# A change to a kernel

A Trainium2 kernel in raw Bass. Each change is traced through the code before it is run; then its result is given, and at the end why.

## The inputs

From the reference program:

~~~python
kernel_name = 'mk_decoder_preln_d1_seqx_r8_fc4bb7'
~~~

The reference program's inputs, by name, type and shape:

~~~text
x: float32 [32, 128, 128]
ctx_1024: float32 [32, 77, 128]
L0_attn_Wq: float32 [128, 128]
L0_attn_bq: float32 [128]
L0_attn_Wk: float32 [128, 128]
L0_attn_bk: float32 [128]
L0_attn_Wv: float32 [128, 128]
L0_attn_bv: float32 [128]
L0_attn_Wo: float32 [128, 128]
L0_attn_bo: float32 [128]
L0_attn_m: float32 [16]
L0_xattn_fm_w: float32 [8, 8]
L0_xattn_fm_b: float32 [8]
L0_xattn_fc_w: float32 [128, 256]
L0_xattn_fc_b: float32 [128]
L0_ffn_router_w: float32 [16, 128]
L0_ffn_gate_up_proj: float32 [16, 128, 256]
L0_ffn_down_proj: float32 [16, 128, 128]
L0_ffn_shared_gate_w: float32 [512, 128]
L0_ffn_shared_up_w: float32 [512, 128]
L0_ffn_shared_down_w: float32 [128, 512]
~~~

## The kernel

This version passes the check below. Parts that the changes do not touch are left out, as marked.

~~~python
import math
from contextlib import ExitStack
import concourse.bass as bass
from concourse import mybir
ALU = mybir.AluOpType
ACT = mybir.ActivationFunctionType
AX = mybir.AxisListType
F32 = mybir.dt.float32
BF16 = mybir.dt.bfloat16
I32 = mybir.dt.int32
U32 = mybir.dt.uint32
P = 128
HEADS, HD = 16, 8
EX = 2 * HD
HALF = HEADS // 2
LN_EPS, L2_EPS = 1e-5, 1e-12
PARTS = 3
Q_PART = (0, 0, 0, 1, 1, 2)
K_PART = (0, 1, 2, 0, 1, 0)
Q_RUNS = ((0, 0, 3), (3, 1, 2), (5, 2, 1))
K_RUNS = ((0, 0, 3), (3, 0, 2), (5, 0, 1))
ROWS = len(Q_PART) * EX
SHIFT_ROWS = ROWS + PARTS
def decoder_layer(nc, t, out):
    B, S, D = t["x"].shape
    KEYS = t["ctx_1024"].shape[1]
    EXPERTS, _, FF3 = t["expert_w"].shape
    FF = FF3 // 3
    SF = t["shared_gateT"].shape[1]
    CH = SF // P
    TOK = B * S
    JP = 4
    NG = B // JP
    GT = JP * S
    JK = JP * KEYS
    JA = 2
    NA = B // JA
    NBUF = 4
    RING = 8
    TILES = TOK // P + EXPERTS
    SLOTS = TILES * P
    ROW = D + 4
    assert S == D == P and FF == P and HEADS * HD == D and GT == 512
    SCORE_SCALE = float(D) ** -0.5
    UNITS = ((0, 6), (6, 11), (11, 16))
    with ExitStack() as ctx:
        def sb(name, shape, dt=F32):
            return ctx.enter_context(nc.sbuf_tensor(name, shape, dt))
        def arena(name, size):
            start = nc.sbuf_base
            ctx.enter_context(nc.sbuf_tensor(name, [P, size // 4], F32))
            def phase():
                at = [start]
                def place(n, shape, dt=F32):
                    tile = nc.alloc_sbuf_tensor_at(n, shape, dt, offset=at[0])
                    words = 1
                    for d in shape[1:]:
                        words *= d
                    at[0] += -(-words * mybir.dt.size(dt) // 32) * 32
                    assert at[0] <= start + size, (n, at[0] - start)
                    return tile
                return place
            return phase
        def sem(name):
            return ctx.enter_context(nc.semaphore(name))
        bank = [ctx.enter_context(nc.psum_tensor(f"bank{i}", [P, 512], F32)) for i in range(8)]
        qparts = nc.dram_tensor("qparts", (PARTS, EX, HEADS, TOK), BF16).ap()
        kparts = nc.dram_tensor("kparts", (PARTS, EX, HEADS, B * KEYS), BF16).ap()
        sorted_in = nc.dram_tensor("sorted_in", (SLOTS, ROW), F32).ap()
        routed = nc.dram_tensor("routed", (TOK + SLOTS, D), F32).ap()
        ident = sb("ident_s", [P, P])
# ... lines 72 to 76 left out
        before = sb("before_b", [P, P], BF16)
# ... lines 78 to 89 left out
        map_b = sb("map_b", [P, 2])
        fcw = sb("fcw", [P, 2, D])
        fcb = sb("fcb", [P, D])
# ... lines 93 to 97 left out
        eps_p = sb("eps_p", [P, 1])
        carrier_p = sb("carrier_p", [P, 1])
        carrier = sb("carrier", [P, 1])
        xs = sb("xs", [P, B, D])
# ... lines 102 to 119 left out
            s[n] = sem(n)
        x_in = [sem(f"x_in{i}") for i in range(2)]
        c_in = [sem(f"c_in{i}") for i in range(2)]
        q_in = [sem(f"q_in{i}") for i in range(NBUF)]
        k_in = [sem(f"k_in{i}") for i in range(NBUF)]
        m_in = [sem(f"m_in{i}") for i in range(NBUF)]
        q_sent = [sem(f"q_sent{i}") for i in range(2)]
        k_sent = [sem(f"k_sent{i}") for i in range(2)]
        t_in = [sem(f"t_in{i}") for i in range(RING)]
        t_out = [sem(f"t_out{i}") for i in range(RING)]
        y_in = [sem(f"y_in{i}") for i in range(2)]
        def seqs(tile, g, n=JP):
            return tile[:, bass.ds(g * n, n)]
        def is_first(g):
            return isinstance(g, int) and g == 0
        def wait_on_copy(v, semaphore, value):
            v.wait_ge(semaphore, value)
            v.tensor_copy(carrier[:], eps[:])
        CONSTS = [(ident, "ident"), (headmask, "headmask"), (signs, "signs"), (signcol, "signcol"),
                  (before_f, "before"), (expert_no, "expert_no"), (tile_no, "tile_no"), (token_no, "token_no"), (slot_no, "slot_no"),
# ... lines 140 to 142 left out
        ROWS_BCAST = [(bqkv[:, 0:D], "L0_attn_bq"), (bqkv[:, D:2 * D], "L0_attn_bk"),
                      (bqkv[:, 2 * D:3 * D], "L0_attn_bv"), (bo[:], "L0_attn_bo"), (fcb[:], "L0_xattn_fc_b")]
        LATE = [(fcw, "fc_wT"), (rw, "router_wT"), (sg, "shared_gateT"), (su, "shared_upT"), (sd, "shared_downT")]
        def ap_of(a):
            return a if isinstance(a, bass.AP) else a[:]
        def sp_phase0(sp):
            sp.dma_start(xs[:, 0:JP], x_seq(0)).then_inc(x_in[0], 16)
            for dst, name in CONSTS:
                sp.dma_start(ap_of(dst), t[name]).then_inc(s["const_in"], 16)
            for dst, name in ROWS_BCAST:
                sp.dma_start(dst, t[name].rearrange("(o f) -> o f", o=1).broadcast_to([P, D])).then_inc(s["const_in"], 16)
        N_CONST = 16 * (len(CONSTS) + len(ROWS_BCAST))
# ... lines 155 to 172 left out
        def x_seq(g):
            return t["x"][bass.ds(g * JP, JP)].rearrange("b p f -> p b f")
        qkv = [sb(f"qkv{i}", [P, JP, 3 * D]) for i in range(2)]
# ... lines 176 to 191 left out
        xn2 = [sb1(f"xn2_{i}", [P, JP, D]) for i in range(2)]
        def sp_phase1(sp):
            sp.dma_start(seqs(xs, 1), x_seq(1)).then_inc(x_in[1], 16)
            with sp.Fori(1, NG // 2) as g2:
                for par in range(2):
                    sp.wait_ge(x_in[par], g2 * 16)
                    sp.dma_start(seqs(xs, g2 * 2 + par), x_seq(g2 * 2 + par)).then_inc(x_in[par], 16)
        def loop1(eng, step):
            step((0, 0, 0), None, None)
            step((1, 1, 0), (0, 0, 0), None)
            with eng.Fori(0, NG // 2 - 1) as g2:
                step((g2 * 2 + 2, 0, g2 + 1), (g2 * 2 + 1, 1, g2), (g2 * 2, 0, g2))
                step((g2 * 2 + 3, 1, g2 + 1), (g2 * 2 + 2, 0, g2 + 1), (g2 * 2 + 1, 1, g2))
            step(None, (NG - 1, 1, NG // 2 - 1), (NG - 2, 0, NG // 2 - 1))
            step(None, None, (NG - 1, 1, NG // 2 - 1))
        def x_of(g, j):
            return xs[:, bass.ds(g * JP + j, 1)].rearrange("p o f -> p (o f)")
# ... lines 209 to 304 left out
        def pool_phase1(p):
            def step(front, middle, back):
                if middle:
                    g, par, _ = middle
                    p.wait_ge(s["rn1"], g + 1)
                    for j in range(JP):
                        qk = qkv[par][:, j, 0:2 * D].rearrange("p (h d) -> p h d", d=HD)
                        r = rn[:, j * 2 * HEADS:(j + 1) * 2 * HEADS].rearrange("p (h o) -> p h o", o=1).broadcast_to([P, 2 * HEADS, HD])
                        p.tensor_tensor(qk, qk, r, ALU.mult).then_inc(s["qkn1"], 1)
                if front:
                    g = front[0]
                    p.wait_ge(s["xn1"], g + 1)
                    p.tensor_tensor(seqs(xs, g), seqs(xs, g),
                                    bo[:].rearrange("p (o f) -> p o f", o=1).broadcast_to([P, JP, D]), ALU.add).then_inc(s["xb1"], 1)
            p.wait_ge(s["const_in"], N_CONST)
            loop1(p, step)
        def pe_phase1(pe):
            def step(front, middle, back):
# ... lines 323 to 350 left out
                if back:
                    g, par, _ = back
                    pe.wait_ge(s["xn2"], g + 1)
                    for j in range(JP):
                        i = pe.transpose(bank[0][:, j * P:(j + 1) * P], xn2[par][:, j], ident[:])
# ... lines 356 to 363 left out
            loop1(pe, step)
        sb2 = early()
        ctxT = sb2("ctxT_s", [P, JK])
        qf = [sb2(f"qf{i}", [P, GT]) for i in range(2)]
        kf = [sb2(f"kf{i}", [P, JK]) for i in range(2)]
        qpart = [sb2(f"qpart{i}", [P, PARTS, GT], BF16) for i in range(2)]
        kpart = [sb2(f"kpart{i}", [P, PARTS, JK], BF16) for i in range(2)]
        res_q = sb2("res_q", [P, GT])
        res_k = sb2("res_k", [P, JK])
        def loop2(eng, body):
            for par in range(2):
                body(par, par, 0)
            with eng.Fori(1, NG // 2) as g2:
                for par in range(2):
                    body(g2 * 2 + par, par, g2)
        def of_half(parts, a, hf, cols):
            return parts[a, :, hf * HALF:(hf + 1) * HALF, cols].rearrange("e h t -> h e t")
        def sp_phase2(sp):
            def ctx_load(g, par):
                sp.dma_start(ctx_s[par][:], t["ctx_1024"][bass.ds(g * JP, JP)].rearrange("b p f -> p b f")).then_inc(c_in[par], 16)
            for par in range(2):
                ctx_load(par, par)
            def body(g, par, g2):
                for hf in range(2):
                    sp.wait_ge(s["klo"], g * 2 + (hf + 1))
                    for a in range(PARTS):
                        sp.dma_start(of_half(kparts, a, hf, bass.ds(g * JK, JK)), kpart[hf][:, a]).then_inc(k_sent[hf], 16)
                for hf in range(2):
                    sp.wait_ge(s["qlo"], g * 2 + (hf + 1))
                    for a in range(PARTS):
                        sp.dma_start(of_half(qparts, a, hf, bass.ds(g * GT, GT)), qpart[hf][:, a]).then_inc(q_sent[hf], 16)
            with sp.Fori(0, NG // 2 - 1) as g2:
                for par in range(2):
                    body(g2 * 2 + par, par, g2)
                    sp.wait_ge(s["ctxTp"], g2 * 2 + (par + 1))
                    ctx_load(g2 * 2 + par + 2, par)
            for par in range(2):
                body(NG - 2 + par, par, NG // 2 - 1)
        def pe_phase2(pe):
            def body(g, par, g2):
                pe.wait_ge(c_in[par], g2 * 16 + 16)
                for j in range(JP):
                    i = pe.transpose(bank[0][:, j * KEYS:(j + 1) * KEYS], ctx_s[par][:, j], ident[0:KEYS, 0:KEYS])
                i.then_inc(s["ctxTp"], 1)
                pe.wait_ge(s["ctxT"], g + 1)
                for hf in range(2):
                    pe.matmul(bank[1 + hf][:, 0:JK], map_w[:, hf], ctxT[:], start=True, stop=True).then_inc(s["zkp"], 1)
                for hf in range(2):
                    pe.matmul(bank[3 + hf][:], map_w[:, hf], xT[:, bass.ds(g * GT, GT)],
                              start=True, stop=True).then_inc(s["zqp"], 1)
                pe.wait_ge(s["kf"], g * 2 + 2)
                for hf in range(2):
                    for j in range(JP):
                        i = pe.transpose(bank[5 + j // 2][0:KEYS, (j % 2) * 2 * P + hf * P:(j % 2) * 2 * P + (hf + 1) * P],
                                         kf[hf][:, j * KEYS:(j + 1) * KEYS], ident[:])
                i.then_inc(s["vp"], 1)
                pe.wait_ge(s["qf"], g * 2 + 2)
                pe.wait_ge(s["v_ready"], g * 2 + 2)
            pe.wait_ge(s["xT2"], NG)
            loop2(pe, body)
        def act_phase2(a):
            def body(g, par, g2):
                a.wait_ge(s["ctxTp"], g + 1)
                a.copy(ctxT[:], bank[0][:, 0:JK]).then_inc(s["ctxT"], 1)
                for hf in range(2):
                    a.wait_ge(s["zkp"], g * 2 + (hf + 1))
                    if hf == 0 and not is_first(g):
                        a.wait_ge(s["klo"], g * 2)
                    a.activation(kf[hf][:], bank[1 + hf][:, 0:JK], ACT.Exp, bias=map_b[:, 1:2]).then_inc(s["kf"], 1)
                for hf in range(2):
                    a.wait_ge(s["zqp"], g * 2 + (hf + 1))
                    if hf == 0 and not is_first(g):
                        a.wait_ge(s["qlo"], g * 2)
                    a.activation(qf[hf][:], bank[3 + hf][:], ACT.Exp, bias=map_b[:, 1:2]).then_inc(s["qf"], 1)
                a.wait_ge(s["vp"], g + 1)
                for jj in range(2):
                    a.copy(vals[:, bass.ds(g * JP + 2 * jj, 2), :, 0:EX],
                           bank[5 + jj][0:KEYS].rearrange("p (j h e) -> p j h e", j=2, e=EX)).then_inc(s["v_ready"], 1)
            a.wait_ge(s["map_ready"], 2)
            loop2(a, body)
        def dve_phase2(v):
            def split(g, hf, src, dst, sent, names, res):
                f, hi, rest, mid, lo = names
                n = g * 2 + hf
                v.wait_ge(s[f], n + 1)
                if not is_first(g):
                    v.wait_ge(sent, g * (16 * PARTS))
                v.tensor_copy(dst[:, 0], src).then_inc(s[hi], 1)
                v.wait_ge(s[hi], n + 1)
                v.tensor_tensor(res, src, dst[:, 0], ALU.subtract).then_inc(s[rest], 1)
                v.wait_ge(s[rest], n + 1)
                v.tensor_copy(dst[:, 1], res).then_inc(s[mid], 1)
                v.wait_ge(s[mid], n + 1)
                v.tensor_tensor(dst[:, 2], res, dst[:, 1], ALU.subtract).then_inc(s[lo], 1)
            def body(g, par, g2):
                for hf in range(2):
                    split(g, hf, kf[hf][:], kpart[hf], k_sent[hf], ("kf", "khi", "kres", "kmid", "klo"), res_k[:])
                for hf in range(2):
                    split(g, hf, qf[hf][:], qpart[hf], q_sent[hf], ("qf", "qhi", "qres", "qmid", "qlo"), res_q[:])
            loop2(v, body)
        late = arena("late", 72704)
        sb3 = late()
        qst = [sb3(f"qst{i}", [SHIFT_ROWS, HEADS, JA * S], BF16) for i in range(NBUF)]
        kst = [sb3(f"kst{i}", [SHIFT_ROWS, HEADS, JA * KEYS], BF16) for i in range(NBUF)]
        mx = sb3("mx", [P, JA, HEADS])
        mres = sb3("mres_s", [P, JA, HEADS])
        mpart = sb3("mpart", [P, JA, PARTS + 1, HEADS], BF16)
# ... lines 471 to 474 left out
        avn = sb3("avn_s", [P, HEADS, EX])
        avnT = sb3("avnT", [P, 2 * P])
        vcur = [sb3(f"vcur{i}", [KEYS, HEADS, EX + 1]) for i in range(2 * JA)]
        Q_LOADS, K_LOADS = 16 * len(Q_PART), 16 * len(K_RUNS)
        def loop3(eng, body, step_a):
            step_a(0, 0, 0)
            step_a(1, 1, 0)
            body(0, 0, 0)
            with eng.Fori(0, NA // NBUF - 1) as g4:
                for r in range(NBUF):
                    body(g4 * NBUF + (r + 1), (r + 1) % NBUF, g4 + (r + 1) // NBUF)
            for g in range(NA - NBUF + 1, NA):
                body(g, g % NBUF, g // NBUF)
        def is_last(g, n=0):
            return isinstance(g, int) and g >= NA - n
        def sp_phase3(sp):
            sp.wait_ge(s["filled"], 16)
            for hf in range(2):
                sp.wait_ge(q_sent[hf], NG * 16 * PARTS)
                sp.wait_ge(k_sent[hf], NG * 16 * PARTS)
            def load(g, r, gb):
                for at, part, n in Q_RUNS:
                    for i in range(n):
                        sp.dma_start(qst[r][(at + i) * EX:(at + i + 1) * EX], qparts[part, :, :, bass.ds(g * JA * S, JA * S)]).then_inc(q_in[r], 16)
                for at, part, n in K_RUNS:
                    sp.dma_start(kst[r][at * EX:(at + n) * EX],
                                 kparts[part:part + n, :, :, bass.ds(g * JA * KEYS, JA * KEYS)].rearrange("a e h t -> (a e) h t")).then_inc(k_in[r], 16)
            def shift(g, r):
                sp.wait_ge(s["mT"], g + 1)
                for j in range(JA):
                    at = j * (PARTS + 1) * HEADS
                    sp.dma_start(qst[r][ROWS:SHIFT_ROWS, :, j * S:(j + 1) * S], mT[r % 2][at:at + PARTS * HEADS]).then_inc(m_in[r], 16)
            load(0, 0, 0)
            load(1, 1, 0)
            load(2, 2, 0)
            def step_a(g, r, gb):
                if g == 0:
                    shift(g, r)
            def body(g, r, gb):
                if not is_last(g, 3):
                    if not (is_first(g)):
                        sp.wait_ge(s["bp"], g * (4 * JA))
                    load(g + 3, (r + 3) % NBUF, None)
                if not is_last(g, 1):
                    shift(g + 1, (r + 1) % NBUF)
            loop3(sp, body, step_a)
        def pe_phase3(pe):
            def scores(g, r, j, u):
                h0, h1 = UNITS[u]
                n = j * len(UNITS) + u
                if not (is_first(g) and n < 2):
                    pe.wait_ge(s["amax"], g * (len(UNITS) * JA) + (n - 1))
                for h in range(h0, h1):
                    i = pe.matmul(bank[n % 2][:, (h - h0) * KEYS:(h - h0 + 1) * KEYS],
                                  qst[r][0:ROWS, h, j * S:(j + 1) * S], kst[r][0:ROWS, h, j * KEYS:(j + 1) * KEYS],
                                  start=True, stop=True)
                i.then_inc(s["ap"], 1)
            def turn_shift(g):
                if not is_first(g):
                    pe.wait_ge(s["mT"], g)
                pe.wait_ge(s["mlo"], g + 1)
                pe.transpose(bank[5][:, 256:256 + S // 2].bitcast(BF16), mpart[:].rearrange("p j a h -> p (j a h)"),
                             ident_b[:]).then_inc(s["mTp"], 1)
            def step_a(g, r, gb):
                pe.wait_ge(q_in[r], gb * Q_LOADS + Q_LOADS)
                pe.wait_ge(k_in[r], gb * K_LOADS + K_LOADS)
                for j in range(JA):
                    for u in range(len(UNITS)):
                        scores(g, r, j, u)
                if g == 0:
                    turn_shift(g)
            def attend(g, r, j, tails, ahead):
                for u in range(5):
                    if u < 4:
                        n = j * 4 + u
                        if not (is_first(g) and n < 2):
                            pe.wait_ge(s["expd"], g * (4 * JA) + (n - 1))
                        for c in range(4):
                            h = 4 * u + c
                            i = pe.matmul(bank[2 + u % 2][0:KEYS, c * S:(c + 1) * S],
                                          kst[r][0:SHIFT_ROWS, h, j * KEYS:(j + 1) * KEYS],
                                          qst[r][0:SHIFT_ROWS, h, j * S:(j + 1) * S], start=True, stop=True)
                        i.then_inc(s["bp"], 1)
                    ahead(u)
                    if u == 1 and tails:
                        tails[0]()
                    if u > 0:
                        n = j * 4 + u - 1
                        pe.wait_ge(s["expd"], g * (4 * JA) + (n + 1))
                        if u == 1:
                            pe.wait_ge(s["v_cur"], g * JA + (j + 1))
                        if u == 1 and not (is_first(g) and j == 0):
                            pe.wait_ge(s["avs"], g * JA + j)
                        for c in range(4):
                            i = pe.matmul(bank[4][32 * c:32 * c + EX + 1, (u - 1) * P:u * P],
                                          av_lhs(g, r, j, 4 * (u - 1) + c), prob[(u - 1) % 2][:, c],
                                          start=True, stop=True)
                        i.then_inc(s["avp"], 1)
                    if u == 2 and tails:
                        tails[1]()
                    if u == 4 and tails:
                        tails[2]()
            def av_lhs(g, r, j, h):
                return vcur[(r % 2) * JA + j][:, h]
            def tail(g, j):
                def t1():
                    pe.wait_ge(s["avs"], g * JA + (j + 1))
                    for u in range(4):
                        i = pe.transpose(bank[6][:, u * P:(u + 1) * P], avs[:, u * P:(u + 1) * P], ident[:])
                    i.then_inc(s["tavp"], 1)
                def t2():
                    pe.wait_ge(s["avn"], g * JA + (j + 1))
                    for k in range(2):
                        i = pe.transpose(bank[7][:, k * P:(k + 1) * P], avn[:, k * HALF:(k + 1) * HALF].rearrange("p h e -> p (h e)"), ident[:])
                    i.then_inc(s["t2p"], 1)
                def t3():
                    pe.wait_ge(s["t2"], g * JA + (j + 1))
                    for k in range(2):
                        i = pe.matmul(bank[5][:, 0:D], avnT[:, k * P:(k + 1) * P], fcw[:, k], start=(k == 0), stop=(k == 1))
                    i.then_inc(s["fcp"], 1)
                return [t1, t2, t3]
            def body(g, r, gb):
                pe.wait_ge(m_in[r], gb * (16 * JA) + 16 * JA)
                first = is_first(g)
                more = not is_last(g, 2)
                rn_, gn = (r + 2) % NBUF, (gb if r < 2 else gb + 1)
                def ahead(j):
                    def f(u):
                        if j == 0 and u == 0 and more:
                            pe.wait_ge(q_in[rn_], gn * Q_LOADS + Q_LOADS)
                            pe.wait_ge(k_in[rn_], gn * K_LOADS + K_LOADS)
                        if j == 0 and u == 3 and not is_last(g, 1):
                            turn_shift(g + 1)
                        if more and u < len(UNITS):
                            scores(g + 2, rn_, j, u)
                    return f
                attend(g, r, 0, [] if first else tail(g - 1, 1), ahead(0))
                attend(g, r, 1, tail(g, 0), ahead(1))
            pe.wait_ge(s["ones_rows"], 2)
            pe.wait_ge(s["weights_in"], 16 * len(LATE))
            loop3(pe, body, step_a)
            for f in tail(NA - 1, 1):
                f()
        def dve_phase3(v):
            def step_a(g, r, gb):
                for n in range(3 * JA):
                    maxima(g, n)
                parts(g)
            def maxima(g, n):
                h0, h1 = UNITS[n % 3]
                v.wait_ge(s["ap"], g * (3 * JA) + (n + 1))
                v.tensor_reduce(mx[:, n // 3, h0:h1], bank[n % 2][:, 0:(h1 - h0) * KEYS].rearrange("p (h k) -> p h k", k=KEYS),
                                AX.X, ALU.max).then_inc(s["amax"], 1)
            def parts(g):
                v.wait_ge(s["amax"], g * (3 * JA) + 3 * JA)
                v.tensor_scalar(mx[:], mx[:], -1.0, None, ALU.mult).then_inc(s["neg"], 1)
                v.wait_ge(s["neg"], g + 1)
                v.tensor_copy(mpart[:, :, 0], mx[:]).then_inc(s["mhi"], 1)
                v.wait_ge(s["mhi"], g + 1)
                v.tensor_tensor(mres[:], mx[:], mpart[:, :, 0], ALU.subtract).then_inc(s["mres"], 1)
                v.wait_ge(s["mres"], g + 1)
                v.tensor_copy(mpart[:, :, 1], mres[:]).then_inc(s["mmid"], 1)
                v.wait_ge(s["mmid"], g + 1)
                v.tensor_tensor(mpart[:, :, 2], mres[:], mpart[:, :, 1], ALU.subtract).then_inc(s["mlo"], 1)
            def tail(g, j, stage):
                b = g * JA + j
                if stage == 1:
                    v.wait_ge(s["tavp"], b + 1)
                    av = bank[6][:].rearrange("p (h w) -> p h w", w=32)
                    v.reciprocal(rden[:], av[:, :, EX:EX + 1].rearrange("p h o -> p (h o)")).then_inc(s["rden"], 1)
                    v.wait_ge(s["rden"], b + 1)
                    v.tensor_tensor(avn[:], av[:, :, 0:EX], rden[:].rearrange("p (h o) -> p h o", o=1).broadcast_to([P, HEADS, EX]),
                                    ALU.mult).then_inc(s["avn"], 1)
                if stage == 2:
                    v.wait_ge(s["fcp"], b + 1)
                    x_b = xs[:, bass.ds(b, 1)].rearrange("p o f -> p (o f)")
                    v.tensor_tensor(x_b, bank[5][:, 0:D], x_b, ALU.add).then_inc(s["x2"], 1)
                    wait_on_copy(v, s["x2"], b + 1)
                    v.bn_stats(stats3[:, bass.ds(b, 1)].rearrange("p o f -> p (o f)"), x_b).then_inc(s["stat3"], 1)
            def body(g, r, gb):
                first = is_first(g)
                more = not is_last(g, 2)
                for j in range(JA):
                    back = None if (first and j == 0) else ((g - 1, 1) if j == 0 else (g, 0))
                    if more:
                        maxima(g + 2, j * 3)
                        maxima(g + 2, j * 3 + 1)
                    if back:
                        tail(*back, 1)
                    if more:
                        maxima(g + 2, j * 3 + 2)
                    v.wait_ge(s["avp"], g * (4 * JA) + (4 * j + 4))
                    v.tensor_copy(avs[:], bank[4][:]).then_inc(s["avs"], 1)
                    if back:
                        tail(*back, 2)
                if more:
                    parts(g + 2)
            v.wait_ge(s["filled"], 16)
            v.memset(mpart[:], 0.0)
            for k in range(2):
                v.memset(kst[2 * k][ROWS:SHIFT_ROWS], 1.0)
                v.memset(kst[2 * k + 1][ROWS:SHIFT_ROWS], 1.0).then_inc(s["ones_rows"], 1)
            v.wait_ge(s["xb2"], 1)
            loop3(v, body, step_a)
            tail(NA - 1, 1, 1)
            tail(NA - 1, 1, 2)
        def act_phase3(a):
            def copy_shift(g, r):
                a.wait_ge(s["mTp"], g + 1)
                a.copy(mT[r % 2][:], bank[5][:, 256:256 + S // 2].bitcast(BF16)).then_inc(s["mT"], 1)
            def step_a(g, r, gb):
                if g == 0:
                    copy_shift(g, r)
            def body(g, r, gb):
                first = is_first(g)
                for j in range(JA):
                    back = None if (first and j == 0) else (g * JA + j - 1)
                    for u in range(4):
                        n = j * 4 + u
                        a.wait_ge(s["bp"], g * (4 * JA) + (n + 1))
                        if not (first and n < 2):
                            a.wait_ge(s["avp"], g * (4 * JA) + (n - 1))
                        a.activation(prob[u % 2][:].rearrange("p c t -> p (c t)"), bank[2 + u % 2][0:KEYS], ACT.Exp,
                                     scale=SCORE_SCALE).then_inc(s["expd"], 1)
                        if j == 0 and u == 2 and not is_last(g, 1):
                            copy_shift(g + 1, (r + 1) % NBUF)
                        if u == 3 and back is not None:
                            a.wait_ge(s["t2p"], back + 1)
                            a.copy(avnT[:], bank[7][:, 0:2 * P]).then_inc(s["t2"], 1)
            loop3(a, body, step_a)
            a.wait_ge(s["t2p"], B)
            a.copy(avnT[:], bank[7][:, 0:2 * P]).then_inc(s["t2"], 1)
        def pool_phase3(p):
            p.wait_ge(s["xn2"], NG)
            p.tensor_tensor(xs[:], xs[:], fcb[:].rearrange("p (o f) -> p o f", o=1).broadcast_to([P, B, D]),
                            ALU.add).then_inc(s["xb2"], 1)
            p.wait_ge(s["v_ready"], 2 * NG)
            p.wait_ge(s["filled"], 16)
            def copy_values(b, k):
                p.tensor_copy(vcur[k][:], vals[:, bass.ds(b, 1)].rearrange("p o h e -> p (o h) e")).then_inc(s["v_cur"], 1)
            for b in range(2 * JA):
                copy_values(b, b)
            with p.Fori(1, B // (2 * JA)) as i:
                for k in range(2 * JA):
                    p.wait_ge(s["avp"], i * (4 * 2 * JA) + (4 * (k + 1) - 4 * 2 * JA))
                    copy_values(i * (2 * JA) + k, k)
        sb4 = late()
        N_LG = B * EXPERTS
# ... lines 723 to 756 left out
        def bc(ap, n):
            return ap.rearrange("p (m o) -> p m o", o=1).broadcast_to([P, ap.shape[1], n])
        def rep(ap, n):
            return ap.rearrange("p (o m) -> p o m", o=1).broadcast_to([P, n, ap.shape[1]])
# ... lines 761 to 855 left out
            def body(n, r, k):
                if not last_tile(n, 1):
                    mul(n + 1, (r + 1) % RING)
                leave(n, r, k)
# ... lines 860 to 864 left out
        BK_GATE, BK_UP, BK_DOWN = (0, 1), (2, 7), (3, 4)
        BK_LOGITS, BK_LG = (2, 5), 6
        BK_RANK, BK_COUNT = 5, 6
        SCALED = -(-B // (2 * CH - 1))
# ... lines 869 to 874 left out
        def last_tile(n, lead):
            return isinstance(n, int) and n >= TILES - lead
# ... lines 877 to 918 left out
            def body(n, r, k):
                if not last_tile(n, 2):
                    turned(n + 2, (r + 2) % RING)
                if not last_tile(n, 1):
                    gated(n + 1, (r + 1) % RING)
                if not (isinstance(n, int) and n < 2) and not last_tile(n, RING - 2):
                    load_rows(n + (RING - 2), (r + RING - 2) % RING)
# ... lines 926 to 936 left out
        def pool_phase4(p):
            p.wait_ge(s["x2"], B)
            p.memset(h_rows[:, :, D:ROW], 0.0).then_inc(s["rows"], 1)
            p.wait_ge(s["rows"], 1)
            p.tensor_copy(h_rows[:, :, D:D + 1].bitcast(I32).rearrange("p b o -> p (b o)"), token_no[:])
            for g in range(NG):
                p.wait_ge(s["xn3"], g + 1)
                p.tensor_copy(h_rows[:, g * JP:(g + 1) * JP, 0:D], xn[g % 2][:]).then_inc(s["h_kept"], 1)
            p.wait_ge(s["pos"], 1)
            p.wait_ge(s["rows"], 1 + B)
            p.wait_ge(s["filled"], 16)
            for b in range(B):
                p.indirect_dma_start(out=sorted_in, out_offset=bass.IndirectOffsetOnAxis(ap=pos[:, b:b + 1].bitcast(U32), axis=0),
                                     in_=h_rows[:, b], in_offset=None).then_inc(s["scat"], 16)
            def body(n, r, k):
                if not is_first(n):
                    p.wait_ge(s["carried"], n)
                p.wait_ge(s["ty"], n + 1)
                p.tensor_tensor(carrier_p[:], eps_p[:], eps_p[:], ALU.add).then_inc(s["carried"], 1)
                p.indirect_dma_start(out=routed, out_offset=bass.IndirectOffsetOnAxis(ap=t_no[r][:].bitcast(U32), axis=0),
                                     in_=t_y[r][:], in_offset=None).then_inc(t_out[r], 16)
            loop_tiles(p, body)
# ... lines 959 to 1011 left out
            def body(n, r, k):
                if not last_tile(n, 2):
                    turn(n + 2, (r + 2) % RING, k + (r + 2) // RING)
                if not last_tile(n, 1):
                    gate_up(n + 1, (r + 1) % RING)
                pe.wait_ge(s["tact"], n + 1)
                if not (isinstance(n, int) and n < 2):
                    pe.wait_ge(s["ty"], n - 1)
                pe.matmul(bank[4 + r % 2][:, 0:D], t_act[r % 2][:], t_w[r][:, 2 * FF:FF3], start=True, stop=True).then_inc(s["tyd"], 1)
# ... lines 1021 to 1025 left out
        def sp_phase4(sp):
            def load_ring(n0, again):
                expert = [sp.value_load(owner[0:1, bass.ds(n0 + r, 1)], min_val=0, max_val=EXPERTS - 1) for r in range(RING)]
                for r in range(RING):
                    if again:
                        sp.wait_ge(s["tyd"], n0 + (r + 1 - RING))
                    sp.dma_start(t_w[r][:], t["expert_w"][bass.ds(expert[r], 1)].rearrange("o h f -> (o h) f")).then_inc(t_in[r], 16)
            sp.wait_ge(s["etile"], 1)
            load_ring(0, False)
            with sp.Fori(1, TILES // RING) as k:
                load_ring(k * RING, True)
            for r in range(RING):
                sp.wait_ge(t_out[r], TILES // RING * 16)
            for g in range(NG):
                if g >= 2:
                    sp.wait_ge(s["res_add"], g - 1)
                sp.dma_start(y_back[g % 2][:], routed[g * GT:(g + 1) * GT].rearrange("(j p) f -> p j f", p=P)).then_inc(y_in[g % 2], 16)
                if g >= 1:
                    store(sp, g - 1)
            store(sp, NG - 1)
            sp.wait_ge(s["res_out"], NG * 16)
# ... lines 1047 to 1050 left out
        def sp_fill(sp):
            sp.wait_ge(s["fill_set"], 2)
            sp.dma_start(sorted_in.rearrange("(p j) r -> p j r", p=P), fill[:]).then_inc(s["filled"], 16)
            for dst, name in LATE:
                sp.dma_start(ap_of(dst), t[name]).then_inc(s["weights_in"], 16)
        def pool_fill(p):
            p.memset(eps_p[:], 0.0)
            p.memset(fill[:], 0.0).then_inc(s["fill_set"], 1)
            p.wait_ge(s["const_in"], N_CONST)
            p.wait_ge(s["fill_set"], 1)
            p.tensor_copy(fill[:, :, D:D + 1].bitcast(I32).rearrange("p j o -> p (j o)"), slot_no[:]).then_inc(s["fill_set"], 1)
        block = ctx.enter_context(nc.Block())
        @block.sync
        def _(sp):
            sp_phase0(sp)
            sp_phase1(sp)
            sp_fill(sp)
            sp_phase2(sp)
            sp_phase3(sp)
            sp_phase4(sp)
        @block.gpsimd
        def _(p):
            pool_fill(p)
            pool_phase1(p)
            pool_phase3(p)
            pool_phase4(p)
        @block.tensor
        def _(pe):
            pe_phase1(pe)
            pe_phase2(pe)
            pe_phase3(pe)
            pe_phase4(pe)
        @block.vector
        def _(v):
            dve_phase0(v)
            dve_phase1(v)
            dve_phase2(v)
            dve_phase3(v)
            dve_phase4(v)
        @block.scalar
        def _(a):
            act_phase0(a)
            act_phase1(a)
            act_phase2(a)
            act_phase3(a)
            act_phase4(a)
def kernel(**inputs):
# ... lines 1098 to 1101 left out
    B, S, D = x.shape
# ... lines 1103 to 1110 left out
    arrays["fm_wT"] = np.tile(fm_w.T, (HEADS, 2 * HALF * 2)).reshape(P, 2, P)
    arrays["fm_b"] = np.tile(np.asarray(inputs["L0_xattn_fm_b"]), HEADS).reshape(P, 1)
# ... lines 1113 to 1128 left out
    arrays["expert_no"] = np.tile(np.arange(experts, dtype=f32), (P, 1))
    arrays["tile_no"] = np.tile(np.arange(tiles, dtype=f32), (P, 1))
# ... lines 1131 to 1134 left out
    for name, a in arrays.items():
        a = np.ascontiguousarray(a)
        feed[f"in_{name}"] = a
        t[name] = nc.dram_tensor(f"in_{name}", a.shape, mybir.dt.from_np(a.dtype), kind="ExternalInput").ap()
    out = nc.dram_tensor("out_x", (B, S, D), F32, kind="ExternalOutput").ap()
# ... lines 1140 to 1143 left out
~~~

## The check

Each version is built for the chip and then run in the instruction-level simulator with its race detector on. The run must end, and the outputs must be finite and agree with the reference within bounds. A version can fail by a data race, a semaphore race, a deadlock, NaN or inf, wrong values, a read of memory that it has not written, or a refusal by the build. The simulator fills memory that was never written with NaN and refuses most reads of bytes that still belong to an earlier tile. The race detector takes semaphore waits and drains, with what follows from them, as order. Queue order serves between TensorE's matmuls and transposes, except in the row-tile case below; on another engine it does not order a compute instruction's write after an earlier compute instruction's read, whatever the distance. It also counts as data races, when nothing orders them, two engines on one PSUM bank and 32-partition quadrant, reads included; two matmuls from different row tiles of one tiling mode into one bank and quadrant; and two Pool instructions in which different Q7 cores both read or both write the same 16 partitions, the cores being counted from each operand's start partition. A wait on an engine's compute instruction covers its earlier compute instructions. Most reads of SBUF or PSUM bytes last written under another tensor's name are refused, padding included.

## Change 1, to the kernel above

~~~diff
--- before.py
+++ after.py
@@ -64,7 +64,7 @@
         def sem(name):
             return ctx.enter_context(nc.semaphore(name))
         bank = [ctx.enter_context(nc.psum_tensor(f"bank{i}", [P, 512], F32)) for i in range(8)]
-        qparts = nc.dram_tensor("qparts", (PARTS, EX, HEADS, TOK), BF16).ap()
+        qparts = nc.dram_tensor("qparts", (HEADS, EX, PARTS, TOK), BF16).ap()
         kparts = nc.dram_tensor("kparts", (PARTS, EX, HEADS, B * KEYS), BF16).ap()
         sorted_in = nc.dram_tensor("sorted_in", (SLOTS, ROW), F32).ap()
         routed = nc.dram_tensor("routed", (TOK + SLOTS, D), F32).ap()
@@ -120,11 +120,10 @@
             s[n] = sem(n)
         x_in = [sem(f"x_in{i}") for i in range(2)]
         c_in = [sem(f"c_in{i}") for i in range(2)]
-        q_in = [sem(f"q_in{i}") for i in range(NBUF)]
-        k_in = [sem(f"k_in{i}") for i in range(NBUF)]
+        parts_in = [sem(f"parts_in{i}") for i in range(NBUF)]
         m_in = [sem(f"m_in{i}") for i in range(NBUF)]
-        q_sent = [sem(f"q_sent{i}") for i in range(2)]
-        k_sent = [sem(f"k_sent{i}") for i in range(2)]
+        q_sent = [[sem(f"q_sent{par}_{hf}") for hf in range(2)] for par in range(2)]
+        k_sent = [[sem(f"k_sent{par}_{hf}") for hf in range(2)] for par in range(2)]
         t_in = [sem(f"t_in{i}") for i in range(RING)]
         t_out = [sem(f"t_out{i}") for i in range(RING)]
         y_in = [sem(f"y_in{i}") for i in range(2)]
@@ -364,77 +363,95 @@
             loop1(pe, step)
         sb2 = early()
         ctxT = sb2("ctxT_s", [P, JK])
-        qf = [sb2(f"qf{i}", [P, GT]) for i in range(2)]
-        kf = [sb2(f"kf{i}", [P, JK]) for i in range(2)]
-        qpart = [sb2(f"qpart{i}", [P, PARTS, GT], BF16) for i in range(2)]
-        kpart = [sb2(f"kpart{i}", [P, PARTS, JK], BF16) for i in range(2)]
-        res_q = sb2("res_q", [P, GT])
-        res_k = sb2("res_k", [P, JK])
+        qf = [[qkv[par][:].rearrange("p j f -> p (j f)")[:, hf * GT:(hf + 1) * GT] for hf in range(2)] for par in range(2)]
+        kf = [[sb2(f"kf{par}_{hf}", [P, JK])[:] for hf in range(2)] for par in range(2)]
+        qpart = [[sb2(f"qpart{par}_{hf}", [P, PARTS, GT], BF16) for hf in range(2)] for par in range(2)]
+        kpart = [[sb2(f"kpart{par}_{hf}", [P, PARTS, JK], BF16) for hf in range(2)] for par in range(2)]
+        res_q = [sb2(f"res_q{hf}", [P, GT]) for hf in range(2)]
+        res_k = [sb2(f"res_k{hf}", [P, JK]) for hf in range(2)]
         def loop2(eng, body):
             for par in range(2):
                 body(par, par, 0)
             with eng.Fori(1, NG // 2) as g2:
                 for par in range(2):
                     body(g2 * 2 + par, par, g2)
-        def of_half(parts, a, hf, cols):
-            return parts[a, :, hf * HALF:(hf + 1) * HALF, cols].rearrange("e h t -> h e t")
-        def sp_phase2(sp):
+        def sp_phase2(sp, prefetch):
             def ctx_load(g, par):
                 sp.dma_start(ctx_s[par][:], t["ctx_1024"][bass.ds(g * JP, JP)].rearrange("b p f -> p b f")).then_inc(c_in[par], 16)
             for par in range(2):
                 ctx_load(par, par)
             def body(g, par, g2):
                 for hf in range(2):
+                    heads = slice(hf * HALF, (hf + 1) * HALF)
                     sp.wait_ge(s["klo"], g * 2 + (hf + 1))
                     for a in range(PARTS):
-                        sp.dma_start(of_half(kparts, a, hf, bass.ds(g * JK, JK)), kpart[hf][:, a]).then_inc(k_sent[hf], 16)
-                for hf in range(2):
+                        sp.dma_start(kparts[a, :, heads, bass.ds(g * JK, JK)].rearrange("e h t -> h e t"),
+                                     kpart[par][hf][:, a]).then_inc(k_sent[par][hf], 16)
+                for hf in range(2):
+                    heads = slice(hf * HALF, (hf + 1) * HALF)
                     sp.wait_ge(s["qlo"], g * 2 + (hf + 1))
-                    for a in range(PARTS):
-                        sp.dma_start(of_half(qparts, a, hf, bass.ds(g * GT, GT)), qpart[hf][:, a]).then_inc(q_sent[hf], 16)
+                    sp.dma_start(qparts[heads, :, :, bass.ds(g * GT, GT)].rearrange("h e a t -> (h e) a t"),
+                                 qpart[par][hf][:]).then_inc(q_sent[par][hf], 16)
             with sp.Fori(0, NG // 2 - 1) as g2:
                 for par in range(2):
                     body(g2 * 2 + par, par, g2)
                     sp.wait_ge(s["ctxTp"], g2 * 2 + (par + 1))
                     ctx_load(g2 * 2 + par + 2, par)
+            all_sent(sp, NG // 2 - 1)
             for par in range(2):
+                prefetch(par)
                 body(NG - 2 + par, par, NG // 2 - 1)
+            prefetch(2)
+        def all_sent(sp, n):
+            for par in range(2):
+                for hf in range(2):
+                    sp.wait_ge(q_sent[par][hf], n * 16)
+                    sp.wait_ge(k_sent[par][hf], n * 16 * PARTS)
         def pe_phase2(pe):
             def body(g, par, g2):
+                first = is_first(g)
                 pe.wait_ge(c_in[par], g2 * 16 + 16)
                 for j in range(JP):
                     i = pe.transpose(bank[0][:, j * KEYS:(j + 1) * KEYS], ctx_s[par][:, j], ident[0:KEYS, 0:KEYS])
                 i.then_inc(s["ctxTp"], 1)
                 pe.wait_ge(s["ctxT"], g + 1)
+                if not first:
+                    pe.wait_ge(s["khi"], g * 2)
                 for hf in range(2):
                     pe.matmul(bank[1 + hf][:, 0:JK], map_w[:, hf], ctxT[:], start=True, stop=True).then_inc(s["zkp"], 1)
+                if not first:
+                    pe.wait_ge(s["qhi"], g * 2)
                 for hf in range(2):
                     pe.matmul(bank[3 + hf][:], map_w[:, hf], xT[:, bass.ds(g * GT, GT)],
                               start=True, stop=True).then_inc(s["zqp"], 1)
                 pe.wait_ge(s["kf"], g * 2 + 2)
+                if not first:
+                    pe.wait_ge(s["v_ready"], g * 2)
                 for hf in range(2):
                     for j in range(JP):
                         i = pe.transpose(bank[5 + j // 2][0:KEYS, (j % 2) * 2 * P + hf * P:(j % 2) * 2 * P + (hf + 1) * P],
-                                         kf[hf][:, j * KEYS:(j + 1) * KEYS], ident[:])
+                                         kf[par][hf][:, j * KEYS:(j + 1) * KEYS], ident[:])
                 i.then_inc(s["vp"], 1)
-                pe.wait_ge(s["qf"], g * 2 + 2)
-                pe.wait_ge(s["v_ready"], g * 2 + 2)
             pe.wait_ge(s["xT2"], NG)
             loop2(pe, body)
         def act_phase2(a):
+            def features(g, par, g2, hf, z, f, part, zp, f_done, hi_done, lo, sent, loads):
+                a.wait_ge(s[zp], g * 2 + (hf + 1))
+                if not (isinstance(g, int) and g < 2):
+                    a.wait_ge(s[lo], g * 2 + (hf - 3))
+                a.activation(f, z, ACT.Exp, bias=map_b[:, 1:2]).then_inc(s[f_done], 1)
+                if not (isinstance(g, int) and g < 2):
+                    a.wait_ge(sent, g2 * (16 * loads))
+                a.activation(part[:, 0], z, ACT.Exp, bias=map_b[:, 1:2]).then_inc(s[hi_done], 1)
             def body(g, par, g2):
                 a.wait_ge(s["ctxTp"], g + 1)
                 a.copy(ctxT[:], bank[0][:, 0:JK]).then_inc(s["ctxT"], 1)
                 for hf in range(2):
-                    a.wait_ge(s["zkp"], g * 2 + (hf + 1))
-                    if hf == 0 and not is_first(g):
-                        a.wait_ge(s["klo"], g * 2)
-                    a.activation(kf[hf][:], bank[1 + hf][:, 0:JK], ACT.Exp, bias=map_b[:, 1:2]).then_inc(s["kf"], 1)
-                for hf in range(2):
-                    a.wait_ge(s["zqp"], g * 2 + (hf + 1))
-                    if hf == 0 and not is_first(g):
-                        a.wait_ge(s["qlo"], g * 2)
-                    a.activation(qf[hf][:], bank[3 + hf][:], ACT.Exp, bias=map_b[:, 1:2]).then_inc(s["qf"], 1)
+                    features(g, par, g2, hf, bank[1 + hf][:, 0:JK], kf[par][hf], kpart[par][hf],
+                             "zkp", "kf", "khi", "klo", k_sent[par][hf], PARTS)
+                for hf in range(2):
+                    features(g, par, g2, hf, bank[3 + hf][:], qf[par][hf], qpart[par][hf],
+                             "zqp", "qf", "qhi", "qlo", q_sent[par][hf], 1)
                 a.wait_ge(s["vp"], g + 1)
                 for jj in range(2):
                     a.copy(vals[:, bass.ds(g * JP + 2 * jj, 2), :, 0:EX],
@@ -442,25 +459,39 @@
             a.wait_ge(s["map_ready"], 2)
             loop2(a, body)
         def dve_phase2(v):
-            def split(g, hf, src, dst, sent, names, res):
-                f, hi, rest, mid, lo = names
-                n = g * 2 + hf
-                v.wait_ge(s[f], n + 1)
+            def body(g, par, g2):
                 if not is_first(g):
-                    v.wait_ge(sent, g * (16 * PARTS))
-                v.tensor_copy(dst[:, 0], src).then_inc(s[hi], 1)
-                v.wait_ge(s[hi], n + 1)
-                v.tensor_tensor(res, src, dst[:, 0], ALU.subtract).then_inc(s[rest], 1)
-                v.wait_ge(s[rest], n + 1)
-                v.tensor_copy(dst[:, 1], res).then_inc(s[mid], 1)
-                v.wait_ge(s[mid], n + 1)
-                v.tensor_tensor(dst[:, 2], res, dst[:, 1], ALU.subtract).then_inc(s[lo], 1)
+                    v.wait_ge(s["qlo"], g * 2)
+                for hf in range(2):
+                    v.wait_ge(s["qhi"], g * 2 + (hf + 1))
+                    v.tensor_tensor(res_q[hf][:], qf[par][hf], qpart[par][hf][:, 0], ALU.subtract).then_inc(s["qres"], 1)
+                for hf in range(2):
+                    v.wait_ge(s["qres"], g * 2 + (hf + 1))
+                    v.tensor_copy(qpart[par][hf][:, 1], res_q[hf][:]).then_inc(s["qmid"], 1)
+                for hf in range(2):
+                    v.wait_ge(s["qmid"], g * 2 + (hf + 1))
+                    v.tensor_tensor(qpart[par][hf][:, 2], res_q[hf][:], qpart[par][hf][:, 1], ALU.subtract).then_inc(s["qlo"], 1)
+            loop2(v, body)
+        def pool_phase2(p):
             def body(g, par, g2):
-                for hf in range(2):
-                    split(g, hf, kf[hf][:], kpart[hf], k_sent[hf], ("kf", "khi", "kres", "kmid", "klo"), res_k[:])
-                for hf in range(2):
-                    split(g, hf, qf[hf][:], qpart[hf], q_sent[hf], ("qf", "qhi", "qres", "qmid", "qlo"), res_q[:])
-            loop2(v, body)
+                if not is_first(g):
+                    p.wait_ge(s["klo"], g * 2)
+                for hf in range(2):
+                    p.wait_ge(s["khi"], g * 2 + (hf + 1))
+                    p.tensor_tensor(res_k[hf][:], kf[par][hf], kpart[par][hf][:, 0], ALU.subtract).then_inc(s["kres"], 1)
+                for hf in range(2):
+                    p.wait_ge(s["kres"], g * 2 + (hf + 1))
+                    p.tensor_tensor(kpart[par][hf][:, 1], res_k[hf][:], eps_p[:].broadcast_to([P, JK]), ALU.add).then_inc(s["kmid"], 1)
+                for hf in range(2):
+                    p.wait_ge(s["kmid"], g * 2 + (hf + 1))
+                    p.tensor_tensor(kpart[par][hf][:, 2], res_k[hf][:], kpart[par][hf][:, 1], ALU.subtract).then_inc(s["klo"], 1)
+            p.wait_ge(s["filled"], 16)
+            p.memset(mpart[:], 0.0).then_inc(s["ones_rows"], 1)
+            for k in range(NBUF):
+                p.wait_ge(s["ones_rows"], k + 1)
+                p.memset(kst[k][ROWS:SHIFT_ROWS], 1.0).then_inc(s["ones_rows"], 1)
+            p.wait_ge(s["ones_rows"], 1 + NBUF)
+            loop2(p, body)
         late = arena("late", 72704)
         sb3 = late()
         qst = [sb3(f"qst{i}", [SHIFT_ROWS, HEADS, JA * S], BF16) for i in range(NBUF)]
@@ -475,7 +506,7 @@
         avn = sb3("avn_s", [P, HEADS, EX])
         avnT = sb3("avnT", [P, 2 * P])
         vcur = [sb3(f"vcur{i}", [KEYS, HEADS, EX + 1]) for i in range(2 * JA)]
-        Q_LOADS, K_LOADS = 16 * len(Q_PART), 16 * len(K_RUNS)
+        LOADS = 16 * (len(Q_PART) + len(K_RUNS))
         def loop3(eng, body, step_a):
             step_a(0, 0, 0)
             step_a(1, 1, 0)
@@ -487,26 +518,21 @@
                 body(g, g % NBUF, g // NBUF)
         def is_last(g, n=0):
             return isinstance(g, int) and g >= NA - n
+        def load_parts(sp, g, r):
+            for at, part, n in Q_RUNS:
+                for i in range(n):
+                    sp.dma_start(qst[r][(at + i) * EX:(at + i + 1) * EX],
+                                 qparts[:, :, part, bass.ds(g * JA * S, JA * S)].rearrange("h e t -> e h t")).then_inc(parts_in[r], 16)
+            for at, part, n in K_RUNS:
+                sp.dma_start(kst[r][at * EX:(at + n) * EX],
+                             kparts[part:part + n, :, :, bass.ds(g * JA * KEYS, JA * KEYS)].rearrange("a e h t -> (a e) h t")).then_inc(parts_in[r], 16)
         def sp_phase3(sp):
-            sp.wait_ge(s["filled"], 16)
-            for hf in range(2):
-                sp.wait_ge(q_sent[hf], NG * 16 * PARTS)
-                sp.wait_ge(k_sent[hf], NG * 16 * PARTS)
-            def load(g, r, gb):
-                for at, part, n in Q_RUNS:
-                    for i in range(n):
-                        sp.dma_start(qst[r][(at + i) * EX:(at + i + 1) * EX], qparts[part, :, :, bass.ds(g * JA * S, JA * S)]).then_inc(q_in[r], 16)
-                for at, part, n in K_RUNS:
-                    sp.dma_start(kst[r][at * EX:(at + n) * EX],
-                                 kparts[part:part + n, :, :, bass.ds(g * JA * KEYS, JA * KEYS)].rearrange("a e h t -> (a e) h t")).then_inc(k_in[r], 16)
+            all_sent(sp, NG // 2)
             def shift(g, r):
                 sp.wait_ge(s["mT"], g + 1)
                 for j in range(JA):
                     at = j * (PARTS + 1) * HEADS
                     sp.dma_start(qst[r][ROWS:SHIFT_ROWS, :, j * S:(j + 1) * S], mT[r % 2][at:at + PARTS * HEADS]).then_inc(m_in[r], 16)
-            load(0, 0, 0)
-            load(1, 1, 0)
-            load(2, 2, 0)
             def step_a(g, r, gb):
                 if g == 0:
                     shift(g, r)
@@ -514,7 +540,7 @@
                 if not is_last(g, 3):
                     if not (is_first(g)):
                         sp.wait_ge(s["bp"], g * (4 * JA))
-                    load(g + 3, (r + 3) % NBUF, None)
+                    load_parts(sp, g + 3, (r + 3) % NBUF)
                 if not is_last(g, 1):
                     shift(g + 1, (r + 1) % NBUF)
             loop3(sp, body, step_a)
@@ -536,8 +562,7 @@
                 pe.transpose(bank[5][:, 256:256 + S // 2].bitcast(BF16), mpart[:].rearrange("p j a h -> p (j a h)"),
                              ident_b[:]).then_inc(s["mTp"], 1)
             def step_a(g, r, gb):
-                pe.wait_ge(q_in[r], gb * Q_LOADS + Q_LOADS)
-                pe.wait_ge(k_in[r], gb * K_LOADS + K_LOADS)
+                pe.wait_ge(parts_in[r], gb * LOADS + LOADS)
                 for j in range(JA):
                     for u in range(len(UNITS)):
                         scores(g, r, j, u)
@@ -601,8 +626,7 @@
                 def ahead(j):
                     def f(u):
                         if j == 0 and u == 0 and more:
-                            pe.wait_ge(q_in[rn_], gn * Q_LOADS + Q_LOADS)
-                            pe.wait_ge(k_in[rn_], gn * K_LOADS + K_LOADS)
+                            pe.wait_ge(parts_in[rn_], gn * LOADS + LOADS)
                         if j == 0 and u == 3 and not is_last(g, 1):
                             turn_shift(g + 1)
                         if more and u < len(UNITS):
@@ -610,7 +634,7 @@
                     return f
                 attend(g, r, 0, [] if first else tail(g - 1, 1), ahead(0))
                 attend(g, r, 1, tail(g, 0), ahead(1))
-            pe.wait_ge(s["ones_rows"], 2)
+            pe.wait_ge(s["ones_rows"], 1 + NBUF)
             pe.wait_ge(s["weights_in"], 16 * len(LATE))
             loop3(pe, body, step_a)
             for f in tail(NA - 1, 1):
@@ -646,6 +670,8 @@
                     v.tensor_tensor(avn[:], av[:, :, 0:EX], rden[:].rearrange("p (h o) -> p h o", o=1).broadcast_to([P, HEADS, EX]),
                                     ALU.mult).then_inc(s["avn"], 1)
                 if stage == 2:
+                    if is_first(g) and j == 0:
+                        v.wait_ge(s["xb2"], 1)
                     v.wait_ge(s["fcp"], b + 1)
                     x_b = xs[:, bass.ds(b, 1)].rearrange("p o f -> p (o f)")
                     v.tensor_tensor(x_b, bank[5][:, 0:D], x_b, ALU.add).then_inc(s["x2"], 1)
@@ -669,12 +695,7 @@
                         tail(*back, 2)
                 if more:
                     parts(g + 2)
-            v.wait_ge(s["filled"], 16)
-            v.memset(mpart[:], 0.0)
-            for k in range(2):
-                v.memset(kst[2 * k][ROWS:SHIFT_ROWS], 1.0)
-                v.memset(kst[2 * k + 1][ROWS:SHIFT_ROWS], 1.0).then_inc(s["ones_rows"], 1)
-            v.wait_ge(s["xb2"], 1)
+            v.wait_ge(s["ones_rows"], 1)
             loop3(v, body, step_a)
             tail(NA - 1, 1, 1)
             tail(NA - 1, 1, 2)
@@ -705,15 +726,14 @@
             a.wait_ge(s["t2p"], B)
             a.copy(avnT[:], bank[7][:, 0:2 * P]).then_inc(s["t2"], 1)
         def pool_phase3(p):
-            p.wait_ge(s["xn2"], NG)
-            p.tensor_tensor(xs[:], xs[:], fcb[:].rearrange("p (o f) -> p o f", o=1).broadcast_to([P, B, D]),
-                            ALU.add).then_inc(s["xb2"], 1)
             p.wait_ge(s["v_ready"], 2 * NG)
-            p.wait_ge(s["filled"], 16)
             def copy_values(b, k):
                 p.tensor_copy(vcur[k][:], vals[:, bass.ds(b, 1)].rearrange("p o h e -> p (o h) e")).then_inc(s["v_cur"], 1)
             for b in range(2 * JA):
                 copy_values(b, b)
+            p.wait_ge(s["xn2"], NG)
+            p.tensor_tensor(xs[:], xs[:], fcb[:].rearrange("p (o f) -> p o f", o=1).broadcast_to([P, B, D]),
+                            ALU.add).then_inc(s["xb2"], 1)
             with p.Fori(1, B // (2 * JA)) as i:
                 for k in range(2 * JA):
                     p.wait_ge(s["avp"], i * (4 * 2 * JA) + (4 * (k + 1) - 4 * 2 * JA))
@@ -1065,13 +1085,14 @@
             sp_phase0(sp)
             sp_phase1(sp)
             sp_fill(sp)
-            sp_phase2(sp)
+            sp_phase2(sp, lambda g: load_parts(sp, g, g))
             sp_phase3(sp)
             sp_phase4(sp)
         @block.gpsimd
         def _(p):
             pool_fill(p)
             pool_phase1(p)
+            pool_phase2(p)
             pool_phase3(p)
             pool_phase4(p)
         @block.tensor
~~~

### Trace

1. Hunks in order.
 - `qparts` becomes (HEADS, EX, PARTS, TOK).
 - `q_in`/`k_in` merge into `parts_in`; `q_sent`/`k_sent` become indexed by par and hf.
 - `qf` becomes views of `qkv`; `kf`, `qpart`, `kpart` are doubled by par; `res_q`, `res_k` by hf.
 - SP phase 2: one q store per half, `all_sent`, prefetch of ring slots 0, 1, 2.
 - PE phase 2: waits on `khi`, `qhi`, `v_ready` of the previous group are added; the closing waits `qf >= 2g+2` and `v_ready >= 2g+2` go.
 - ACT phase 2: a second Exp writes the bf16 high part.
 - DVE phase 2 keeps q only; the new Pool phase 2 takes k, plus the memsets of `mpart` and `kst` rows 96..98.
 - Phase 3: `LOADS`, `load_parts`, `ones_rows` 5, the `xb2` wait moved into the DVE tail, the Pool xs add moved later, SP's `filled` wait gone.

2. Layout of q. The store `"h e a t -> (h e) a t"` gives partition h*16+e over 8 heads, 128 partitions. The h stride is 16 times the e stride, so the merge is exact. The load `qparts[:, :, part, ...]` turned to `e h t` fills 16 partitions with 16 heads and 256 tokens, the shape of the `qst` slice. Values agree with the former layout.

3. Does prefetch read rows not yet stored? Slots 0 and 1 need batches 0..3 (phase 2 group 0), slot 2 batches 4..5 (group 1). `all_sent(sp, NG // 2 - 1)` waits for 16*(NG/2-1) on each q semaphore and 48*(NG/2-1) on each k one. These are exactly the increments issued so far, so full counts. With NG/2-1 at least 1, which the steady loop implies, groups 0 and 1 are in DRAM. Closed.

4. Does prefetch overwrite the arena while `fill` is still being read? SP no longer waits on `filled`. Before the first prefetch it has waited on `klo`, and Pool reaches `klo` only after `p.wait_ge(s["filled"], 16)`. The order carries over.

5. `parts_in` counts: 6 q DMAs plus 3 k DMAs are 9*16 = 144 per load, equal to `LOADS`. The reload of slot 0 (group 4) is issued in body(1) after `bp >= 8`, which PE reaches after its wait for 144. No mixed increments.

6. ACT reuse. At g=2, hf=0 the wait is `klo >= 1`, group 0's first half; at g=3, hf=1 it is 4, group 1's second half. Readers of `kf` in PE are covered by ACT's own `vp` wait. For the high part at g=2, g2=1: `k_sent[0][hf] >= 48`, `q_sent[0][hf] >= 16`, the full counts of group 0. At the last group g=NG-1, g2=NG/2-1, again full counts. Closed.

7. `qf` in `qkv`: columns 0..511 and 512..1023 of 1536, same tensor name. ACT's first write follows `zqp`, after PE's `xT2 >= NG`. The last phase 1 readers are partly in omitted lines (pe_phase1, act_phase1), so nothing is charged here. The early arena's size is also omitted, so its total cannot be formed.

8. Pool phase 2. All operands are SBUF. `eps_p` holds 0.0, so the add is a rounding copy into bf16. Group 0: `khi` 1, 2, then `kres` 1, 2, `kmid` 1, 2, `klo` 1, 2; group 1 first waits `klo >= 2` before reusing `res_k`. The memsets are chained by `ones_rows` 1..5, and the Pool waits for 5 before its loop, which separates the operands that start at partition 96 from those at 0. The Trainium skill's GPSIMD page says consecutive Pool instructions are no barrier between cores; the waits cover each dependent pair.

9. PSUM inside phase 2. Banks 1 and 2 for group g wait `khi >= 2g`; banks 3 and 4 wait `qhi >= 2g`; banks 5 and 6 wait `v_ready >= 2g`. Bank 0 is covered by `ctxT >= g` from the previous body. At g=1 these are 2, 2, 2, 1: each matches group 0's reads. Inside the loop every bank is safe.

10. What about the last group's reads, with no next body to wait for them? The removed block held `pe.wait_ge(s["v_ready"], g * 2 + 2)`; PE now leaves phase 2 having waited only for `v_ready >= 2(NG-1)`. ACT still has, for g=NG-1, the second k Exp, the q Exps, and two copies out of `bank[5 + jj][0:KEYS]`, the last being `v_ready` 2NG-1 and 2NG. Each phase 3 bank needs its own check.

11. Banks 0 and 1, first scores. Bank 0's reader is finished by `ctxT >= NG`. Bank 1's last read is the hf=0 high part, issued on ACT before the `kf` increment of hf=1. PE waited `kf >= 2NG`, which covers it.

12. Banks 2, 3 and 4 in attend(0) come after `m_in[0] >= 32`. That comes from `shift(0)`, which SP issues after `all_sent(sp, NG // 2)`, hence after the last `qlo`, `qhi` and `khi`. Ordered.

13. Bank 5. `step_a(0)` calls `turn_shift(0)` before any body: `pe.transpose(bank[5][:, 256:256 + S // 2].bitcast(BF16), ...)`. Its waits are `mlo >= 1` only, since `mT` is skipped for the first group. PE's waits before it are `ones_rows >= 5`, `weights_in`, `parts_in[0] >= 144`, and `amax` up to 4 in scores.
 - `ones_rows` 5 is incremented before Pool's loop2.
 - `parts_in[0]` comes from prefetch(0), issued before the bodies of NG-2 and NG-1.
 - `amax` and `mlo` come from DVE. DVE has left phase 2 with `qhi >= 2NG`, then waits `ones_rows >= 1` and `ap`.
 - ACT increments `qhi` 2NG before it waits `vp >= NG` and copies bank 5. A wait on `qhi` covers earlier ACT instructions, not the later copies.

14. Could another path carry `v_ready` 2NG to PE by then? Pool waits for it at the start of pool_phase3, then gives `v_cur`, which PE first awaits in attend. `xb2` now follows that same Pool wait, and formerly stood in front of DVE's loop3; it has moved to tail stage 2, after step_a. `mT` from ACT would follow the copies, but PE waits on it only at g=1, after this transpose. No path remains.

15. The pair is therefore ACT's read of bank 5, partitions 0..KEYS-1, all 512 columns (two batches of 256), and PE's write of columns 256..319 on all 128 partitions. The bytes overlap, and so do bank and quadrant. The Trainium skill's PSUM page says two engines on one bank and quadrant collide, with colliding readers mostly getting wrong data. Even if the DVE chain usually takes longer than the copies, that time is not a wait.

16. Remaining places. Bank 6 is first written in the first tail after `v_cur`, so ordered after `v_ready` 2NG. Bank 7 was not used in phase 2. The xs add finishes before DVE's first residual by `xb2 >= 1` in tail(0, 0, 2); later tails follow on the same queue. `mpart`'s memset precedes DVE by `ones_rows >= 1`.

17. Weighing. Layout, counts, ring reuse and prefetch close. The dropped closing wait leaves the last bank 5 copy unordered with `turn_shift(0)`, on every schedule as far as semaphores go, and nothing found earlier stops the run. The forecast is a data race report on PSUM bank 5 between the scalar engine's value copy and TensorE's first shift transpose.

Verdict before the run: it fails with a data race (chance of passing: 6 in 100).

### Result

The version failed with a data race.

~~~text
PsumBankConflict: PSUM bank conflict (core 0): PE WRITE(bank5) and the earlier Activation READ(bank5) both use PSUM bank 5, partitions 0-31, and nothing orders them: the earlier instruction is Activation instruction #217 and engine PE is only synchronized with Activation instructions through #216.
Prior Instruction I-5544 : ACT TensorCopy out=[dt.float32@vals_set:R[Activation_tmp_5551][[8704, 77], [17, 32], [1, 16]]] in=[dt.float32@bank5_set:[[512, 77], [1, 512]]]  update:S[v_ready]++1
Current Instruction I-1829 :  PE Matmult wait:S[mlo]>=1 out=[dt.bfloat16@bank5_set+512:[[1024, 128], [1, 128]]] in=[dt.bfloat16@ident_b_set:[[128, 128], [1, 128]], dt.bfloat16@mpart_97_set:[[128, 128], [1, 128]]] start_tensor_calc=True stop_tensor_calc=True is_transpose=True tile_size=(128, 128) tile_position=(0, 0)  update:S[mTp]++1
~~~

## Trying a fix

Steps 13 to 15 found it. Activation #217, reading all 512 columns of bank 5 on 77 partitions, is the last group's `jj == 0` copy; the PE transpose waiting on `mlo` is `turn_shift(0)`. PE, synchronized only through #216, needs `v_ready` 2NG before phase 3.

~~~diff
--- before.py
+++ after.py
@@ -635,4 +635,5 @@
                 attend(g, r, 0, [] if first else tail(g - 1, 1), ahead(0))
                 attend(g, r, 1, tail(g, 0), ahead(1))
+            pe.wait_ge(s["v_ready"], 2 * NG)
             pe.wait_ge(s["ones_rows"], 1 + NBUF)
             pe.wait_ge(s["weights_in"], 16 * len(LATE))
~~~

ACT increments `v_ready` twice per group, so 2NG is the last copy and covers every earlier ACT read of PSUM, banks 5 and 6 included. No cycle arises: those copies need `vp` NG, which PE gives before phase 3, and no SP, Pool or DVE step before them needs phase 3. The remaining risk is a later fault in phase 3 or in left-out lines; the printed bank, ring and `xb2` orders close, so a pass is likely. Chance of passing: 88 in 100.

The patched version passed the check.

The pass confirms that step 13's missing order was the fault; the patched version was not run on a chip. The patch cures it and gives up one overlap: the first scores now wait for the last value copies. The cause's "before phase 3" is too early: those scores use banks 0 and 1, so only `turn_shift(0)` needs the order, and the wait could stand just ahead of that transpose. A count of 2NG-1 would do there: it is the increment of the last `jj == 0` copy, and the one later copy reads bank 6, whose first phase 3 write is ordered through `v_cur`.

## Why change 1 failed

The deciding rule is the check's: two engines on one PSUM bank and quadrant must be ordered, reads included. Before the change, the closing `pe.wait_ge(s["v_ready"], g * 2 + 2)` gave that order on the last trip. The Trainium skill's PSUM page says that a real overlap raises `PSUM_COLLISION`, and a colliding reader mostly gets wrong data. A chip is exposed whenever the copy runs late.

The trace in hindsight. The forecast was right. Steps 10, 13 and 14 decided it: the dropped closing wait, the missing cover of bank 5, and the search for another path.

Step 14 has one false word: "PE waits on it only at g=1". `turn_shift` waits on `mT` for every group but the first, that is from g=1 on. The conclusion stands, as g=0 skips it.

Step 7 leaves the `qkv` readers and the early arena's size open, because they stand in left-out lines. The patched version's pass settles both doubts for the simulator.

To carry over. When a wait at the end of a loop body is moved to the start of the next body, the last trip loses it unless another path gives the same order. Check each buffer that trip still has in use against the conflicting accesses by the following phase, each engine's first at least; for a PSUM bank and quadrant these include any access by another engine, reads included. Follow the semaphores to see which instruction of the earlier engine they really cover.
